# A change to a kernel

A Trainium2 kernel in raw Bass. Each change is traced through the code before it is run; then its result is given, and at the end why.

## The inputs

From the reference program:

~~~python
kernel_name = 'mk_adaln_d2_jaxref_r8_0219d5'
~~~

The reference program's inputs, by name, type and shape:

~~~text
L0_attn_x: float32 [8, 512, 128]
L0_attn_norm1_g: float32 [128]
L0_attn_norm1_b: float32 [128]
L0_attn_qkv_w: float32 [384, 128]
L0_attn_proj_w: float32 [128, 128]
L0_attn_proj_b: float32 [128]
L0_attn_norm2_g: float32 [128]
L0_attn_norm2_b: float32 [128]
L0_attn_fc1_w: float32 [512, 128]
L0_attn_fc1_b: float32 [512]
L0_attn_fc2_w: float32 [128, 512]
L0_attn_fc2_b: float32 [128]
L0_ffn_Wg: float32 [8, 128, 512]
L0_ffn_Wu: float32 [8, 128, 512]
L0_ffn_Wd: float32 [8, 512, 128]
L0_c: float32 [8, 128]
L0_wmod: float32 [128, 768]
L1_attn_Wqkv: float32 [128, 384]
L1_attn_Wout: float32 [128, 128]
L1_attn_head_scales: float32 [8]
L1_attn_head_dirs: float32 [8, 3]
L1_ffn_Wq: float32 [16, 64, 128]
L1_ffn_Wk: float32 [16, 64, 128]
L1_ffn_Wv: float32 [8, 64, 128]
L1_ffn_Ws: float32 [16, 8, 128]
L1_ffn_Wd: float32 [16, 8, 128]
L1_ffn_Wo: float32 [8, 128, 64]
L1_c: float32 [8, 128]
L1_wmod: float32 [128, 768]
~~~

## The kernel

This version passes the check below. Parts that the changes do not touch are left out, as marked.

~~~python
from contextlib import ExitStack
import concourse.bass as bass
from concourse import mybir
F32 = mybir.dt.float32
F32R = mybir.dt.float32r
BF16 = mybir.dt.bfloat16
ALU = mybir.AluOpType
ACT = mybir.ActivationFunctionType
X_AXIS = mybir.AxisListType.X
P = 128
NB = 8
T = 512
NT = T // P
H0, D0 = 16, 8
NJ = 4
NE = 8
H1, D1 = 8, 16
HS, DS = 16, 64
NP = HS // 2
NQ = 8
GROUP = 4
NG = HS // GROUP
TG = 8
OGN = P // TG
HALF = OGN // 2
NBACK = HS // 2 // NJ
QUERIES_AT = (8, 11)
BACK_AT = (13, 5)
MIXED_AT = (9, 10)
RESULT_AT = 12
BUILD_BEFORE = 4
HEAD1_SHARE, FINISH_SHARE = 0.35, 1.6
NPROD = 3
EPS_LN, EPS_ATTN = 1e-5, 1e-6
BIG = 3.0e38
MASKED = -1.0e30
SA0, CA0, GA0, SB0, CB0, GB0, SA1, CA1, GA1, SB1, CB1, GB1 = range(12)
LNS = 6
# ... lines 39 to 41 left out
MARKS = {"load": 1, "attn0": 24, "moe_in": 3, "experts": NE * NJ, "attn1": E1 + 6, "gates": 13,
         "values": NQ * NT + 1}
VALUES_V = [n for n in range(NQ * NT) if n % 4 == 3]
LAST_VALUES_V = [n for n in range(NQ * NT) if n % 2]
def values_v(b):
    return LAST_VALUES_V if isinstance(b[0], int) and sum(b) == NB - 1 else VALUES_V
def by_pool(n, by_v):
    return n - by_vector(n, by_v)
def by_vector(n, by_v):
    return sum(m < n for m in by_v)
def head_steps():
    steps = [("queries", 0), ("queries", 1)]
    for m in range(N2):
        i, h = m // HS, m % HS
        if i < NT - 1 and h in QUERIES_AT:
            steps.append(("queries", 2 * (i + 1) + QUERIES_AT.index(h)))
        if h == BACK_AT[0]:
            steps.append(("back", 2 * i))
        if i >= 1 and h == BACK_AT[1]:
            steps.append(("back", 2 * i - 1))
        if i >= 1 and h in MIXED_AT:
            steps.append(("mixed", 2 * (i - 1) + MIXED_AT.index(h)))
        if i >= 1 and h == RESULT_AT:
            steps.append(("result", i - 1))
        steps.append(("head", m))
    end = len(steps)
    steps += [("rest", 0)] * 5 + [("back", 2 * NT - 1)] + [("rest", 0)] * 4
    steps += [("mixed", 2 * (NT - 1)), ("mixed", 2 * NT - 1), ("rest", 0), ("result", NT - 1)]
    return steps, end
HEAD_STEPS, FINISH_AT = head_steps()
STEP_AT = {step: k for k, step in enumerate(HEAD_STEPS) if step[0] != "rest"}
TURN = [sum(kind != "rest" for kind, _ in HEAD_STEPS[:k + 1]) for k in range(len(HEAD_STEPS))]
NTURNS = TURN[-1]
COPIED = [sum(kind not in ("rest", "result", "back") for kind, _ in HEAD_STEPS[:k + 1]) for k in range(len(HEAD_STEPS))]
NCOPIED = COPIED[-1]
BUILD_AT = {STEP_AT["mixed", 2 * i] - BUILD_BEFORE: i for i in range(NT)}
MARKS["begin"] = BEGIN = 2
MARKS["heads"] = FINISH_AT - BEGIN
CLOSE_AT = STEP_AT["mixed", 2 * (NT - 1)]
MARKS["finish"] = (CLOSE_AT - FINISH_AT + 1) // 2
MARKS["close"] = len(HEAD_STEPS) + 1 - CLOSE_AT
CLOSE_BEHIND, BEGIN_BEHIND = 4, 28
def weight(name, m):
    return HEAD1_SHARE if name == "attn1" and A1 < m <= E1 else FINISH_SHARE if name == "finish" else 1
def mark_of(k):
    return k + 1 if k < BEGIN else k + 1 - BEGIN if k < FINISH_AT else (k - FINISH_AT) // 2 + 1 if k < CLOSE_AT else k + 1 - CLOSE_AT
def step_of(k):
    return (*HEAD_STEPS[k], TURN[k]) if 0 <= k < len(HEAD_STEPS) else ("rest", 0, 0)
def build(nc, a, row_table, out):
    ctx = ExitStack()
    with ctx:
        def sb(name, shape, dt=F32):
            return ctx.enter_context(nc.sbuf_tensor(name, shape, dt))
        def sem(name, per=0):
            s = ctx.enter_context(nc.semaphore(name))
            return s, per
# ... lines 98 to 127 left out
        HQ = HS // NQ
# ... lines 129 to 140 left out
        def part(at, shape):
            n = 1
            for x in shape:
                n *= x
            names = "abcd"[:len(shape)]
            v = arena[:, at:at + n]
            return v if len(shape) == 1 else v.rearrange(f"p ({' '.join(names)}) -> p {' '.join(names)}", **dict(zip(names, shape)))
# ... lines 148 to 192 left out
        mixv = sb("mixv", [P, NT, HS, NE])
        masko = sb("masko", [P, NT, HS, NE])
        maskR = sb("maskR", [P, NT * OGN, NE])
        pv = sb("pv", [P, 2, NE * DS])
        prod = sb("prod", [P, NPROD, HS * NE * DS // NQ])
        vals = sb("vals", [P, NT, HS, DS])
        keys = sb("keys", [P, HS, T], F32R)
        q_high = sb("q_high", [P, 3, HS // 2, P], F32R)
        q_low = sb("q_low", [P, 3, HS // 2, P], F32R)
        nmax = sb("nmax", [P, 2])
        pr = sb("pr", [P, 2, T])
        prT = sb("prT", [P, 3, T])
        oaT = sb("oaT", [P, NP, P])
        den = sb("den", [P, 2, HS])
        rden = sb("rden", [P, 2, HS // 2])
# ... lines 208 to 212 left out
        mask_rows = nc.dram_tensor("mask_rows", (NT * P, HS * NE), F32, kind="Internal").ap()
        out_rows = nc.dram_tensor("out_rows", (NT, P, HS * DS), F32, kind="Internal").ap()
        bank = [ctx.enter_context(nc.psum_tensor(f"bank{i}", [P, T], F32)) for i in range(8)]
        F0, F1, F2, F3, S0, S1, TB, OB = bank
        def tiles(t):
            return t[:, :].rearrange("p (i c) -> p i c", i=NT)
        def wait(eng, s, b, k):
            number, offset = b
            k += offset * s[1]
            assert isinstance(number, int) or s[1] + k > 0, (s[0], offset, k)
            if not (isinstance(number, int) and number * s[1] + k <= 0):
                eng.wait_ge(s[0], number * s[1] + k)
# ... lines 225 to 305 left out
        pv_ps = sem("pv_ps", NT)
        pv_r = sem("pv_r", NT)
        vprod_r = sem("vprod_r", by_pool(NQ * NT, VALUES_V))
        vprod_v = sem("vprod_v", len(VALUES_V))
        vals_r = sem("vals_r", NQ * NT)
        k_ps = sem("k_ps", NP)
        kh_r = sem("kh_r", HS)
        ks_r = sem("ks_r", NP)
        ql_r = sem("ql_r", 2 * NT)
        q_both = sem("q_both", 2 * NT)
        s_ps = sem("s_ps", NTURNS)
        s_out = sem("s_out", NCOPIED)
        nmax_r = sem("nmax_r", N2)
        p_T = sem("p_T", N2)
        pT_r = sem("pT_r", N2)
        hdB_r = sem("hdB_r", 1)
# ... lines 322 to 328 left out
        on_r = sem("on_r", 2 * NT)
# ... lines 330 to 332 left out
        xout_r = sem("xout_r", NT)
# ... lines 334 to 375 left out
        NTURN = len(turns)
        def schedule(stages, work):
            running = {}
            def marks_of(parts):
                return [(name, b, m) for name, b, *some in parts for m in (some[0] if some else range(1, MARKS[name] + 1))]
            def run(name, b, m):
                if name in stages:
                    if m == 1:
                        running[name] = [stages[name](b), 0]
                    stage = running[name]
                    while stage[1] < m:
                        stage[1] = next(stage[0], 10 ** 6)
            for main, beside in work:
                main, beside = marks_of(main), marks_of(beside)
                total = sum(weight(name, m) for name, _, m in beside)
                done = before = 0
                for n, mark in enumerate(main, 1):
                    run(*mark)
                    while done < len(beside) and (before * len(main) < n * total or n == len(main)):
                        before += weight(beside[done][0], beside[done][2])
                        run(*beside[done])
                        done += 1
        FRONT_A = ("load", "attn0", "moe_in")
        FRONT_B = ("attn1", "gates")
        def program(eng, stages):
            def of(names, b, offset=0):
                return [(name, (b, offset)) for name in names]
            def after_heads(b, offset=0):
                return [("finish", (b, offset)), ("values", (b, offset + 1), range(1, CLOSE_BEHIND + 1)), ("close", (b, offset)),
                        ("values", (b, offset + 1), range(CLOSE_BEHIND + 1, BEGIN_BEHIND + 1)), ("begin", (b, offset + 1)),
                        ("values", (b, offset + 1), range(BEGIN_BEHIND + 1, MARKS["values"] + 1))]
# ... lines 407 to 411 left out
                eng.reg_mov(second, b)
                c = eng.snap(second, min_val=1, max_val=NB - 2)
                schedule(stages, [(of(("experts",), c, 1), after_heads(c, -1))])
            last = NB - 1
            schedule(stages, [(of(("heads",), last - 1), of(FRONT_B, last)),
                              (after_heads(last, -1), []), (of(("heads", "finish", "close"), last), [])])
        def queries_of(bank_k, odd):
            return bank_k[DS * odd:DS * odd + DS, :].rearrange("p (a t) -> p a t", a=4)
        def own_half(part, j, odd):
            return part[DS * odd:DS * odd + DS, j % 3, :, :].rearrange("p (a o) t -> p a o t", o=2)[:, :, odd, :]
        def other_half(part, j, odd):
            return part[DS - DS * odd:2 * DS - DS * odd, j % 3, :, :].rearrange("p (a o) t -> p a o t", o=2)[:, :, odd, :]
        def value_piece(n):
            i, q = n // NQ, n % NQ
            return (prod[:, n % NPROD, :].rearrange("p (h d e) -> p h d e", h=HQ, e=NE),
                    pv[:, i % 2, :].rearrange("p (e d) -> p d e", e=NE).unsqueeze(1).to_broadcast([P, HQ, DS, NE]),
                    mixv[:, i, HQ * q:HQ * q + HQ, :].unsqueeze(2).to_broadcast([P, HQ, DS, NE]))
        @block.sync
        def _(sp):
# ... lines 431 to 446 left out
            def expert(b, e):
                wait(sp, down_ps, b, NJ * (e - 1) if e >= 2 else 0)
                sp.dma_start(Wg[:, e % 2, :], a["L0_ffn_Wg"][e, :, :]).then_inc(experts_in[e % 2][0], 16)
                sp.dma_start(Wu[:, e % 2, :], a["L0_ffn_Wu"][e, :, :]).then_inc(experts_in[e % 2][0], 16)
                sp.dma_start(Wd[:, e % 2, :, :], a["L0_ffn_Wd"][e, :, :].rearrange("(j p) c -> p j c", p=P)).then_inc(experts_in[e % 2][0], 16)
            def experts(b):
                for e in range(2, NE):
                    yield NJ * (e - 1) + 2
                    expert(b, e)
                yield MARKS["experts"]
            def load(b):
                wait(sp, x3_r, b, 0)
                sp.dma_start(xin[:, :, :], a["L0_attn_x"][bass.ds(b[0] + b[1], 1), :, :].rearrange("o (i p) c -> p (o i) c", p=P)).then_inc(x_in[0], 16)
                if isinstance(b[0], int) and sum(b) == 0:
                    sp.wait_ge(table_out[0], 16)
                sp.dma_start(rows0[:, :, :].rearrange("p m c -> p (m c)"), row_table[bass.ds(b[0] + b[1], 1), 0:3 * P].to_broadcast([P, 3 * P])).then_inc(x_in[0], 16)
                wait(sp, WoutG_r, b, 0)
                sp.dma_start(rows1a[:, :], row_table[bass.ds(b[0] + b[1], 1), 3 * P:4 * P].to_broadcast([P, P])).then_inc(rows1a_in[0], 16)
                expert(b, 0)
                expert(b, 1)
                yield 1
            def values(b):
                wait(sp, masko_r, b, 1)
                sp.dma_start(mask_rows.rearrange("(i p) c -> p i c", p=P), masko[:, :, :, :].rearrange("p i h e -> p i (h e)")).then_inc(mask_out[0], 16)
                yield CLOSE_BEHIND
                wait(sp, mask_out, b, 16)
                sp.dma_start(maskR[:, :, :], mask_rows.rearrange("(n t) (h e) -> (t h) n e", t=TG, e=NE)).then_inc(mask_in[0], 16)
                yield NQ * NT // 2
                wait(sp, xout_r, b, 0)
                sp.dma_start(rows1b[:, :], row_table[bass.ds(b[0] + b[1], 1), 4 * P:5 * P].to_broadcast([P, P])).then_inc(rows1b_in[0], 16)
                yield MARKS["values"]
            def head_rows(b, i):
                wait(sp, on_r, b, 2 * (i + 1))
                sp.dma_start(out_rows[i, :, :], on[:, :, :].rearrange("p h d -> p (h d)")).then_inc(on_out[0], 16)
                wait(sp, on_out, b, 16 * (i + 1))
                sp.dma_start(onR[:, :, :], out_rows[i, :, :].rearrange("(g t) (h d) -> (t h) g d", t=TG, d=DS)).then_inc(onR_in[0], 16)
            def heads(b):
                for i in range(NT - 1):
                    yield mark_of(STEP_AT["back", 2 * i + 1] + 1)
                    head_rows(b, i)
                yield MARKS["heads"]
            def finish(b):
                yield MARKS["finish"] - 1
                head_rows(b, NT - 1)
                yield MARKS["finish"]
            def close(b):
                yield MARKS["close"] - 1
                wait(sp, xout_r, b, NT)
                sp.dma_start(out[bass.ds(b[0] + b[1], 1), :, :].rearrange("o (i p) c -> p (o i) c", p=P), xout[:, :, :]).then_inc(stored[0], 16)
                yield MARKS["close"]
# ... lines 497 to 518 left out
            def cut(tile, n, size, inner, k):
                view = tile.rearrange("p (n s) -> p n s", n=n)
                g.affine_select(out=view, in_=view, compare_op=ALU.is_ge, fill=0.0, base=0,
                                pattern=[[-size, n], [0, inner]], channel_multiplier=1).then_inc(const_g[0], 1)
                g.wait_ge(const_g[0], k)
                g.affine_select(out=view, in_=view, compare_op=ALU.is_ge, fill=0.0, base=size - 1,
                                pattern=[[size, n], [0, inner]], channel_multiplier=-1).then_inc(const_g[0], 1)
# ... lines 526 to 532 left out
            def rstd_of(b, n):
                wait(g, ln_eps, b, n + 1)
                g.tensor_tensor(rstd[:, :], vareps[:, :], minus_half[:, :], ALU.pow).then_inc(ln_rstd[0], 1)
            def attn0(b):
                rstd_of(b, 0)
                yield 1
                rstd_of(b, 1)
                yield 14
                rstd_of(b, 2)
                wait(g, x2_r, b, 1)
                g.tensor_tensor(x2g, x2[:, :, :], rows0[:, 2:3, :].to_broadcast([P, NT, P]), ALU.mult).then_inc(x2g_r[0], 1)
                wait(g, x2g_r, b, 1)
                wait(g, x_in, b, 32)
                g.tensor_tensor(xg[:, :, :], x2g, xin[:, :, :], ALU.add).then_inc(xg_r[0], 1)
                yield 24
            def moe_in(b):
                rstd_of(b, 3)
                yield 3
# ... lines 551 to 582 left out
            def values(b):
                wait(g, mix_g, b, 3)
                for n in range(NQ * NT):
                    if n not in values_v(b):
                        wait(g, pv_r, b, n // NQ + 1)
                        if n >= NPROD:
                            wait(g, vals_r, b, n - NPROD + 1)
                        g.tensor_tensor(*value_piece(n), ALU.mult).then_inc(vprod_r[0], 1)
                    yield n + 1
            def heads(b):
                wait(g, rows1b_in, b, 16)
                g.tensor_tensor(WoG[:, :, :], WoT[:, :, :], rows1b[0:DS, :].unsqueeze(1).to_broadcast([DS, NE, P]), ALU.mult).then_inc(WoG_r[0], 1)
                yield MARKS["heads"]
# ... lines 596 to 598 left out
        def _(pe):
            def transposes(dst, src, src_tiles=NT):
                for i in range(src_tiles):
                    last = pe.transpose(dst[:, i * P:(i + 1) * P], src(i), ident[:, :])
                return last
# ... lines 604 to 629 left out
            def ln_turn(b, n, dst):
                wait(pe, ln_n, b, n + 1)
                transposes(dst, lambda i: nrm[:, i, :]).then_inc(ln_T[0], 1)
# ... lines 633 to 685 left out
            def moe_in(b):
                yield 2
                ln_turn(b, 3, F1)
                yield 3
# ... lines 690 to 713 left out
            def attn1(b):
# ... lines 715 to 731 left out
                for n in range(N1 + 3):
                    if n < N1:
# ... lines 734 to 740 left out
                        pe.matmul(f[:, 0:w], q1T[:, i * P:(i + 1) * P], k1z[:, h, 0:w], start=True, stop=False, skip_group_check=True)
                        pe.matmul(f[:, w - P:w], ident_bf[:, :], causal_bf[:, :], start=False, stop=True, skip_group_check=True).then_inc(s1_ps[0], 1)
                    if 2 <= n <= N1 + 1:
                        m = n - 2
# ... lines 745 to 772 left out
            def gates(b):
                wait(pe, ln_evac, b, 5)
                wait(pe, x5_r, b, 1)
                for k, f in enumerate((F0, F2)):
                    for i in range(2):
                        t = 2 * k + i
                        last = pe.matmul(f[:, i * 256:(i + 1) * 256], hdT[:, t * P:(t + 1) * P], gatesT[:, :], start=True, stop=True)
                    last.then_inc(gate_ps[0], 1)
                yield MARKS["gates"]
            def values(b):
                wait(pe, pT_r, b, 0)
                wait(pe, oa_r, b, 0)
                for n in range(NQ * NT):
                    if n == 0:
                        for i in range(2):
                            pe.matmul((TB, OB)[i][:, :], hdT[:, i * P:(i + 1) * P], WvT[:, :], start=True, stop=True).then_inc(pv_ps[0], 1)
                    if n % NQ == 0 and n // NQ in (1, 2):
                        i = n // NQ + 1
                        if i == 2:
                            wait(pe, s_out, b, 0)
                            wait(pe, xout_r, b, 0)
                        pe.matmul((S0, S1)[i % 2][:, :], hdT[:, i * P:(i + 1) * P], WvT[:, :], start=True, stop=True).then_inc(pv_ps[0], 1)
                    if n % 4 == 2:
                        p = n // 4
                        if p < 2:
                            wait(pe, hdB_r, b, 1)
                            wait(pe, pv_r, b, p + 1)
                        if p >= 2:
                            wait(pe, ks_r, b, p - 1)
                        pe.matmul((TB, OB)[p % 2][:, :], WkT[:, p * P:(p + 1) * P], hdB[:, :], start=True, stop=True).then_inc(k_ps[0], 1)
                    yield n + 1
            def begin(b):
                wait(pe, pv_r, b, NT)
                yield from steps(b, 0, BEGIN)
            def heads(b):
                wait(pe, ks_r, b, NP)
                yield from steps(b, BEGIN, FINISH_AT)
            def finish(b):
                yield from steps(b, FINISH_AT, CLOSE_AT)
            def close(b):
                yield from steps(b, CLOSE_AT, len(HEAD_STEPS) + 1)
            def steps(b, first, end):
                for k in range(first, end):
                    kind, x, turn = step_of(k)
                    bank_k = (S0, S1)[turn % 2]
                    if kind != "rest" and turn > 2:
                        before = TURN.index(turn - 2)
                        what, y = HEAD_STEPS[before]
                        if what == "result":
                            wait(pe, xout_r, b, y + 1)
                        elif what == "back":
                            wait(pe, on_r, b, y + 1)
                        else:
                            wait(pe, s_out, b, COPIED[before])
                        if what == "queries":
                            wait(pe, ql_r, b, y + 1)
                    if kind == "queries":
                        for p in range(4):
                            last = pe.matmul(bank_k[:, p * P:(p + 1) * P], WqT[:, (4 * (x % 2) + p) * P:(4 * (x % 2) + p + 1) * P], hdB[:, (x // 2) * P:(x // 2 + 1) * P], start=True, stop=True)
                        last.then_inc(s_ps[0], 1)
                    if kind == "head":
                        i, h = x // HS, x % HS
                        j = 2 * i + h // (HS // 2)
                        h2 = h % (HS // 2)
                        if h2 == 0:
                            wait(pe, q_both, b, j + 1)
                        pe.matmul(bank_k[:, :], q_high[:, j % 3, h2, :], keys[:, h, :], start=True, stop=False)
                        pe.matmul(bank_k[:, :], q_low[:, j % 3, h2, :], keys[:, h, :], start=False, stop=True).then_inc(s_ps[0], 1)
                    if kind == "back":
                        wait(pe, oa_r, b, NBACK * (x + 1))
                        for p in range(NJ):
                            last = pe.transpose(bank_k[:, p * P:(p + 1) * P], oaT[:, NJ * (x % 2) + p, :], ident[:, :])
                        last.then_inc(s_ps[0], 1)
                    if kind == "mixed":
                        wait(pe, onR_in, b, 16 * (x // 2 + 1))
                        wait(pe, spread_r, b, x // 2 + 1)
                        for g in range(HALF):
                            n = HALF * (x % 2) + g
                            last = pe.matmul(bank_k[0:DS, g * NE * TG:(g + 1) * NE * TG], onR[:, n, :], spread[:, n, :], start=True, stop=True)
                        last.then_inc(s_ps[0], 1)
                    if kind == "result":
                        wait(pe, s_out, b, COPIED[STEP_AT["mixed", 2 * x + 1]])
                        wait(pe, WoG_r, b, 1)
                        for e in range(NE):
                            last = pe.matmul(bank_k[:, 0:P], ymT[:, e, :], WoG[:, e, :], start=(e == 0), stop=(e == NE - 1))
                        last.then_inc(s_ps[0], 1)
                    kind, m, turn = step_of(k - 2)
                    if kind == "head":
                        wait(pe, s_out, b, COPIED[k - 2])
                        if m >= 1:
                            wait(pe, pT_r, b, m)
                        transposes(TB, lambda j: pr[:, m % 2, j * P:(j + 1) * P]).then_inc(p_T[0], 1)
                    kind, m, turn = step_of(k - 3)
                    if kind == "head" and m % 2:
# ... lines 867 to 884 left out
        def _(s):
# ... lines 886 to 901 left out
            def ln_out(b, n, dst, src, scale, bias):
                wait(s, ln_T, b, n)
                s.activation(dst, src, ACT.Identity, scale=scale, bias=bias).then_inc(ln_evac[0], 1)
# ... lines 905 to 925 left out
            def moe_in(b):
                yield 2
                wait(s, modB_r, b, 1)
                ln_out(b, 3, h1T[:, :], F1[:, :], modB[:, CB0:CB0 + 1], modB[:, SB0:SB0 + 1])
                yield 3
            def experts(b):
                for n in range(NE * NJ):
                    wait(s, gu_g, b, n + 1)
                    if n >= 2:
                        wait(s, act_r, b, n - 1)
                    s.activation(silu[:, n % 2, :], F0[:, :], ACT.Silu).then_inc(silu_r[0], 1)
                    yield n + 1
                yield MARKS["experts"]
            def attn1(b):
# ... lines 940 to 942 left out
                wait(s, qkv1_ps, b, 1)
                s.activation(q1T[:, :], F0[:, :], ACT.Copy).then_inc(q1_r[0], 1)
                wait(s, qkv1_ps, b, 3)
                s.activation(v1[:, :, :, 0:D1], F3[:, :].rearrange("p (i h d) -> p i h d", i=NT, h=H1), ACT.Copy).then_inc(v1_r[0], 1)
                wait(s, k1_r, b, 1)
                for h in range(H1 // 2):
                    s.activation(k1z[:, h, :], k1T, ACT.Copy, scale=head_of16[:, h:h + 1]).then_inc(k1z_r[0][0], 1)
                yield A1
                for n in range(N1 + 2):
                    if n >= 2:
                        m = n - 2
                        w = (m // H1 + 1) * P
                        wait(s, p1_T, b, m + 1)
                        s.activation(p1T[:, m % 2, 0:w], F3[:, 0:w], ACT.Copy).then_inc(p1T_r[0], 1)
                    if n < N1:
                        w = (n // H1 + 1) * P
# ... lines 959 to 964 left out
                wait(s, att1_T, b, 1)
                s.activation(attT[:, :], F0[:, :], ACT.Copy).then_inc(attT1_r[0], 1)
                yield E1 + 5
                wait(s, pv_ps, b, 0)
                ln_out(b, 5, hdT[:, :], F1[:, :], modB[:, CB1:CB1 + 1], modB[:, SB1:SB1 + 1])
                yield MARKS["attn1"]
            def gates(b):
                for k, f in enumerate((F0, F2)):
                    wait(s, gate_ps, b, k + 1)
                    for i in range(2):
                        last = s.activation(gate[:, :, 2 * k + i, :, :].rearrange("p g h e -> p g (h e)"),
                                            f[:, i * 256:(i + 1) * 256].rearrange("p (g c) -> p g c", g=2), ACT.Copy)
                    last.then_inc(gate_r[0], 1)
                yield 7
                wait(s, topk_v, b, 6)
                s.activation(sigd[:, :, :], top[:, :, 0:NT * HS], ACT.Exp, scale=-1.0).then_inc(sig_e[0], 1)
                yield MARKS["gates"]
            def values(b):
                wait(s, vals_r, b, 0)
                for n in range(NQ * NT):
                    if n == 0 or n % NQ == NQ // 2:
                        for i in (0, 1) if n == 0 else (n // NQ + 1,) if 1 <= n // NQ < NT - 1 else ():
                            wait(s, pv_ps, b, i + 1)
                            if i >= 2:
                                wait(s, vals_r, b, NQ * (i - 1))
                            s.activation(pv[:, i % 2, :], (TB, OB, S0, S1)[i][:, :], ACT.Copy).then_inc(pv_r[0], 1)
                    if n % 4 == 3:
                        p = n // 4
                        wait(s, k_ps, b, p + 1)
                        for odd in range(2):
                            r = DS * odd
                            s.activation(keys[r:r + DS, 2 * p + odd, :], (TB, OB)[p % 2][r:r + DS, :], ACT.Copy).then_inc(kh_r[0], 1)
                    if n == 0:
                        wait(s, ql_r, b, 0)
                        s.activation(hdB[:, :], hdT[:, :], ACT.Copy).then_inc(hdB_r[0], 1)
                    if n == NQ * NT // 2:
                        wait(s, stored, b, 0)
                        wait(s, rden_r, b, 0)
                        s.activation(xout[:, :, :], x5[:, :, :], ACT.Copy).then_inc(xcopy_r[0], 1)
                    yield n + 1
            def begin(b):
                yield from steps(b, 0, BEGIN)
            def heads(b):
                yield from steps(b, BEGIN, FINISH_AT)
            def finish(b):
                yield from steps(b, FINISH_AT, CLOSE_AT)
            def close(b):
                yield from steps(b, CLOSE_AT, len(HEAD_STEPS) + 1)
            def steps(b, first, end):
                for k in range(first, end):
                    kind, m, _ = step_of(k - 4)
                    if kind == "head" and m % GROUP == GROUP - 1:
                        c, i = m // GROUP, m // HS
                        wait(s, o_ps, b, c + 1)
                        s.activation(oaT[:, GROUP // 2 * (c % NG):GROUP // 2 * (c % NG + 1), :].rearrange("p h q -> p (h q)"), OB[:, 0:GROUP // 2 * P], ACT.Copy).then_inc(oa_r[0], 1)
                    kind, m, _ = step_of(k - 2)
                    if kind == "head":
                        wait(s, p_T, b, m + 1)
                        s.activation(prT[:, m % 3, :], TB[:, :], ACT.Copy).then_inc(pT_r[0], 1)
                    kind, x, _ = step_of(k - 2)
                    if kind == "queries":
                        wait(s, ql_r, b, x + 1)
                        for part in (q_high, q_low):
                            for odd in range(2):
                                last = s.activation(other_half(part, x, odd), own_half(part, x, odd), ACT.Copy)
                        last.then_inc(q_both[0], 1)
                    kind, x, turn = step_of(k)
                    bank_k = (S0, S1)[turn % 2]
                    if kind == "queries":
                        wait(s, s_ps, b, turn)
                        for odd in range(2):
                            last = s.activation(own_half(q_high, x, odd), queries_of(bank_k, odd), ACT.Copy)
                        last.then_inc(s_out[0], 1)
                    if kind == "head":
                        wait(s, nmax_r, b, x + 1)
                        if x >= 2:
                            wait(s, p_T, b, x - 1)
                        i, h = x // HS, x % HS
                        if h == 0 and i >= 2:
                            wait(s, rden_r, b, 2 * (i - 1))
                        s.activation(pr[:, x % 2, :], bank_k[:, :], ACT.Exp, bias=nmax[:, x % 2:x % 2 + 1], accum_out=den[:, i % 2, h:h + 1]).then_inc(s_out[0], 1)
                    if kind == "mixed":
                        wait(s, s_ps, b, turn)
                        if x % 2 == 0 and x:
                            wait(s, xout_r, b, x // 2)
                        to = ymT[:, :, P // 2 * (x % 2):P // 2 * (x % 2 + 1)].rearrange("d e (g t) -> d g e t", t=TG)
                        of = bank_k[0:DS, :].rearrange("d (g e t) -> d g e t", g=HALF, e=NE)
                        s.activation(to, of, ACT.Copy).then_inc(s_out[0], 1)
                    if k + 1 == end or mark_of(k + 1) > mark_of(k):
                        yield mark_of(k)
# ... lines 1055 to 1058 left out
        def _(v):
# ... lines 1060 to 1098 left out
            def floor_gate(g, s, w, k):
                v.tensor_scalar(s, g, 0.0, 2.0, ALU.is_ge, ALU.mult).then_inc(setup_v[0], 1)
                v.wait_ge(setup_v[0], k + 1)
                v.tensor_scalar(s, s, -1.0, None, ALU.add).then_inc(setup_v[0], 1)
                v.wait_ge(setup_v[0], k + 2)
                v.tensor_tensor(w, g, s, ALU.mult).then_inc(setup_v[0], 1)
                v.wait_ge(setup_v[0], k + 3)
                v.tensor_scalar(w, w, 0.25, None, ALU.max).then_inc(setup_v[0], 1)
                v.wait_ge(setup_v[0], k + 4)
                v.tensor_tensor(g, w, s, ALU.mult).then_inc(setup_v[0], 1)
                v.wait_ge(setup_v[0], k + 5)
# ... lines 1110 to 1123 left out
            def stats_of(b, n, src):
                for i in range(NT):
                    last = v.bn_stats(stats[:, i, :], src[:, i, :])
                last.then_inc(ln_stats[0], 1)
                wait(v, ln_stats, b, n + 1)
                v.memset(pause[:, :], 0.0)
                for i in range(NT):
                    last = v.bn_aggr(mv[:, i, :], stats[:, i, :])
                last.then_inc(ln_mv[0], 1)
                wait(v, ln_mv, b, n + 1)
                v.tensor_scalar(vareps[:, :], mv[:, :, 1], EPS_LN, None, ALU.add).then_inc(ln_eps[0], 1)
            def norm_of(b, n, src):
                wait(v, ln_rstd, b, n + 1)
                for i in range(NT):
                    last = v.tensor_scalar(nrm[:, i, :], src[:, i, :], mv[:, i, 0:1], rstd[:, i:i + 1], ALU.subtract, ALU.mult)
                last.then_inc(ln_n[0], 1)
# ... lines 1140 to 1203 left out
            def moe_in(b):
                wait(v, ln_evac, b, 0)
                v.tensor_scalar(modB[:, :], mod[:, bass.ds(b[0] + b[1], 1), :].rearrange("p o m -> p (o m)"), 1.0, None, ALU.mult).then_inc(modB_r[0], 1)
                wait(v, x3_r, b, 1)
                stats_of(b, 3, x3)
                yield 1
                norm_of(b, 3, x3)
                yield 3
            def experts(b):
                for n in range(NE * NJ):
                    wait(v, silu_r, b, n + 1)
                    wait(v, gu_u, b, n + 1)
                    if n >= 3:
                        wait(v, down_ps, b, n - 2)
                    v.tensor_tensor(act[:, n % 3, :], (F2, F3)[n % 2][:, :], silu[:, n % 2, :], ALU.mult).then_inc(act_r[0], 1)
                    yield n + 1
            def attn1(b):
# ... lines 1221 to 1234 left out
                for n in range(N1 + 3):
# ... lines 1236 to 1239 left out
                    if n < N1:
                        w = (n // H1 + 1) * P
                        wait(v, s1_ps, b, n + 1)
                        if n >= 2:
                            wait(v, p1_r, b, n - 1)
                        v.tensor_reduce(nmax1[:, n % 2:n % 2 + 1], (F0, F2)[n % 2][:, 0:w], X_AXIS, ALU.max, negate=True).then_inc(nmax1_r[0], 1)
                    yield A1 + 1 + n
                wait(v, o1_ps, b, NT)
# ... lines 1248 to 1262 left out
            def gates(b):
# ... lines 1264 to 1266 left out
                def wide(t):
                    return t.unsqueeze(2).to_broadcast([P, n, NE])
                wait(v, gate_r, b, 2)
                v.tensor_reduce(top[:, 0, :], g, X_AXIS, ALU.max).then_inc(topk_v[0], 1)
                for r in range(2):
                    one = (oh1, oh2)[r]
# ... lines 1273 to 1278 left out
                    wait(v, topk_g, b, r + 1)
                    v.tensor_reduce(pick[:, :], cand, X_AXIS, ALU.max).then_inc(topk_v[0], 1)
                    yield 4 + 6 * r
                    wait(v, topk_v, b, k + 3)
                    v.tensor_tensor(one, cand, wide(pick[:, :]), ALU.is_equal).then_inc(topk_v[0], 1)
                    yield 5 + 6 * r
                    if r == 0:
# ... lines 1286 to 1288 left out
                        wait(v, topk_v, b, 5)
                        v.tensor_reduce(top[:, 1, :], g, X_AXIS, ALU.max).then_inc(topk_v[0], 1)
                        yield 7
                wait(v, sig_e, b, 1)
# ... lines 1293 to 1297 left out
                wait(v, mask_in, b, 0)
                v.tensor_tensor(masko[:, :, :, :].rearrange("p i h e -> p (i h) e"), oh1[:, half:n, :], oh2[:, half:n, :], ALU.add).then_inc(masko_r[0], 1)
                yield MARKS["gates"]
            def values(b):
                wait(v, mix_g, b, 3)
                wait(v, oa_r, b, 0)
                for n in range(NQ * NT + 1):
# ... lines 1305 to 1309 left out
                    if n >= 1:
                        m = n - 1
                        i, q = m // NQ, m % NQ
                        if m not in values_v(b):
                            wait(v, vprod_r, b, by_pool(m + 1, values_v(b)))
                        else:
                            wait(v, vprod_v, b, by_vector(m + 1, values_v(b)))
                        v.tensor_reduce(vals[:, i, HQ * q:HQ * q + HQ, :], prod[:, m % NPROD, :].rearrange("p (h d e) -> p h d e", h=HQ, e=NE), X_AXIS, ALU.add).then_inc(vals_r[0], 1)
                    if n % 4 == 3:
                        p = n // 4
                        for odd in range(2):
                            r = DS * odd
                            wait(v, kh_r, b, 2 * p + odd + 1)
                            last = v.tensor_tensor(keys[DS - r:2 * DS - r, 2 * p + odd, :], (TB, OB)[p % 2][r:r + DS, :], keys[r:r + DS, 2 * p + odd, :], ALU.subtract)
                        last.then_inc(ks_r[0], 1)
                    yield n + 1
            def begin(b):
                yield from steps(b, 0, BEGIN)
            def heads(b):
                wait(v, xcopy_r, b, 1)
                yield from steps(b, BEGIN, FINISH_AT)
            def finish(b):
                yield from steps(b, FINISH_AT, CLOSE_AT)
            def close(b):
                yield from steps(b, CLOSE_AT, len(HEAD_STEPS) + 1)
            def steps(b, first, end):
                for k in range(first, end):
                    kind, m, _ = step_of(k - 1)
                    if kind == "result":
                        wait(v, s_ps, b, TURN[k - 1])
                        v.tensor_tensor(xout[:, m, :], (S0, S1)[TURN[k - 1] % 2][:, 0:P], xout[:, m, :], ALU.add).then_inc(xout_r[0], 1)
                    kind, m, turn = step_of(k)
                    if kind == "head":
                        wait(v, s_ps, b, turn)
                        if m >= 2:
                            wait(v, s_out, b, COPIED[STEP_AT["head", m - 2]])
                        v.tensor_reduce(nmax[:, m % 2:m % 2 + 1], (S0, S1)[turn % 2][:, :], X_AXIS, ALU.max, negate=True).then_inc(nmax_r[0], 1)
                    kind, m, turn = step_of(k - 1)
                    if kind == "queries":
                        wait(v, s_out, b, COPIED[k - 1])
                        for odd in range(2):
                            last = v.tensor_tensor(own_half(q_low, m, odd), queries_of((S0, S1)[turn % 2], odd), own_half(q_high, m, odd), ALU.subtract)
                        last.then_inc(ql_r[0], 1)
                    kind, m, turn = step_of(k - 1)
                    if kind == "back":
                        half = slice(HS // 2 * (m % 2), HS // 2 * (m % 2) + HS // 2)
                        wait(v, s_out, b, COPIED[STEP_AT["head", HS // 2 * (m + 1) - 1]])
                        v.reciprocal(rden[:, m % 2, :], den[:, m // 2 % 2, half]).then_inc(rden_r[0], 1)
                        wait(v, rden_r, b, m + 1)
                        wait(v, s_ps, b, turn)
                        v.tensor_tensor(on[:, half, :], (S0, S1)[turn % 2][:, :].rearrange("p (h d) -> p h d", d=DS), rden[:, m % 2, :].unsqueeze(2).to_broadcast([P, HS // 2, DS]), ALU.mult).then_inc(on_r[0], 1)
                    if k in BUILD_AT:
                        i = BUILD_AT[k]
                        wait(v, mask_in, b, 16)
                        if i:
                            wait(v, s_ps, b, TURN[STEP_AT["mixed", 2 * i - 1]])
                        v.tensor_tensor(spread[:, :, :].rearrange("p g (e t) -> p (g e) t", t=TG),
                                        maskR[:, OGN * i:OGN * i + OGN, :].rearrange("p g e -> p (g e)").unsqueeze(2).to_broadcast([P, OGN * NE, TG]),
                                        head_of16[:, :].unsqueeze(1).to_broadcast([P, OGN * NE, TG]), ALU.mult).then_inc(spread_r[0], 1)
                    if k + 1 == end or mark_of(k + 1) > mark_of(k):
                        yield mark_of(k)
# ... lines 1371 to 1373 left out
NAMES = ['L0_attn_x', 'L0_attn_norm1_g', 'L0_attn_norm1_b', 'L0_attn_qkv_w', 'L0_attn_proj_w', 'L0_attn_proj_b',
# ... lines 1375 to 1378 left out
def kernel(**inputs):
# ... lines 1380 to 1385 left out
    for name in NAMES:
        x = _np.ascontiguousarray(inputs[name])
        arrays[f"in_{name}"] = x
        aps[name] = nc.dram_tensor(f"in_{name}", x.shape, _mybir.dt.from_np(x.dtype), kind="ExternalInput").ap()
    out = nc.dram_tensor("out_0", (NB, T, P), F32, kind="ExternalOutput").ap()
    row_table = nc.dram_tensor("row_table", (NB, 5 * P), F32, kind="Internal").ap()
# ... lines 1392 to 1395 left out
~~~

## The check

Each version is built for the chip and then run in the instruction-level simulator with its race detector on. The run must end, and the outputs must be finite and agree with the reference within bounds. A version can fail by a data race, a semaphore race, a deadlock, NaN or inf, wrong values, a read of memory that it has not written, or a refusal by the build. The simulator fills memory that was never written with NaN and refuses most reads of bytes that still belong to an earlier tile.

## Change 1, to the kernel above

~~~diff
--- before.py
+++ after.py
@@ -24,9 +24,9 @@
 OGN = P // TG
 HALF = OGN // 2
 NBACK = HS // 2 // NJ
-QUERIES_AT = (8, 11)
-BACK_AT = (13, 5)
-MIXED_AT = (9, 10)
+QUERIES_AT = (4, 8)
+BACK_AT = (14, 6)
+MIXED_AT = 10
 RESULT_AT = 12
 BUILD_BEFORE = 4
 HEAD1_SHARE, FINISH_SHARE = 0.35, 1.6
@@ -59,8 +59,8 @@
             steps.append(("back", 2 * i))
         if i >= 1 and h == BACK_AT[1]:
             steps.append(("back", 2 * i - 1))
-        if i >= 1 and h in MIXED_AT:
-            steps.append(("mixed", 2 * (i - 1) + MIXED_AT.index(h)))
+        if i >= 1 and h == MIXED_AT:
+            steps += [("mixed", 2 * (i - 1)), ("mixed", 2 * i - 1)]
         if i >= 1 and h == RESULT_AT:
             steps.append(("result", i - 1))
         steps.append(("head", m))
@@ -196,9 +196,8 @@
         pv = sb("pv", [P, 2, NE * DS])
         prod = sb("prod", [P, NPROD, HS * NE * DS // NQ])
         vals = sb("vals", [P, NT, HS, DS])
-        keys = sb("keys", [P, HS, T], F32R)
-        q_high = sb("q_high", [P, 3, HS // 2, P], F32R)
-        q_low = sb("q_low", [P, 3, HS // 2, P], F32R)
+        keys = sb("keys", [P, NP, T])
+        qs = sb("qs", [P, 3, NP // 2, P])
         nmax = sb("nmax", [P, 2])
         pr = sb("pr", [P, 2, T])
         prT = sb("prT", [P, 3, T])
@@ -309,10 +308,7 @@
         vprod_v = sem("vprod_v", len(VALUES_V))
         vals_r = sem("vals_r", NQ * NT)
         k_ps = sem("k_ps", NP)
-        kh_r = sem("kh_r", HS)
-        ks_r = sem("ks_r", NP)
-        ql_r = sem("ql_r", 2 * NT)
-        q_both = sem("q_both", 2 * NT)
+        keys_r = sem("keys_r", NP)
         s_ps = sem("s_ps", NTURNS)
         s_out = sem("s_out", NCOPIED)
         nmax_r = sem("nmax_r", N2)
@@ -415,12 +411,6 @@
             last = NB - 1
             schedule(stages, [(of(("heads",), last - 1), of(FRONT_B, last)),
                               (after_heads(last, -1), []), (of(("heads", "finish", "close"), last), [])])
-        def queries_of(bank_k, odd):
-            return bank_k[DS * odd:DS * odd + DS, :].rearrange("p (a t) -> p a t", a=4)
-        def own_half(part, j, odd):
-            return part[DS * odd:DS * odd + DS, j % 3, :, :].rearrange("p (a o) t -> p a o t", o=2)[:, :, odd, :]
-        def other_half(part, j, odd):
-            return part[DS - DS * odd:2 * DS - DS * odd, j % 3, :, :].rearrange("p (a o) t -> p a o t", o=2)[:, :, odd, :]
         def value_piece(n):
             i, q = n // NQ, n % NQ
             return (prod[:, n % NPROD, :].rearrange("p (h d e) -> p h d e", h=HQ, e=NE),
@@ -798,46 +788,50 @@
                             wait(pe, hdB_r, b, 1)
                             wait(pe, pv_r, b, p + 1)
                         if p >= 2:
-                            wait(pe, ks_r, b, p - 1)
+                            wait(pe, keys_r, b, p - 1)
                         pe.matmul((TB, OB)[p % 2][:, :], WkT[:, p * P:(p + 1) * P], hdB[:, :], start=True, stop=True).then_inc(k_ps[0], 1)
                     yield n + 1
             def begin(b):
                 wait(pe, pv_r, b, NT)
                 yield from steps(b, 0, BEGIN)
             def heads(b):
-                wait(pe, ks_r, b, NP)
+                wait(pe, keys_r, b, NP)
                 yield from steps(b, BEGIN, FINISH_AT)
             def finish(b):
                 yield from steps(b, FINISH_AT, CLOSE_AT)
             def close(b):
                 yield from steps(b, CLOSE_AT, len(HEAD_STEPS) + 1)
+            def free(b, turn):
+                if turn > 2:
+                    before = TURN.index(turn - 2)
+                    what, y = HEAD_STEPS[before]
+                    if what == "result":
+                        wait(pe, xout_r, b, y + 1)
+                    elif what == "back":
+                        wait(pe, on_r, b, y + 1)
+                    else:
+                        wait(pe, s_out, b, COPIED[before])
             def steps(b, first, end):
                 for k in range(first, end):
                     kind, x, turn = step_of(k)
                     bank_k = (S0, S1)[turn % 2]
-                    if kind != "rest" and turn > 2:
-                        before = TURN.index(turn - 2)
-                        what, y = HEAD_STEPS[before]
-                        if what == "result":
-                            wait(pe, xout_r, b, y + 1)
-                        elif what == "back":
-                            wait(pe, on_r, b, y + 1)
-                        else:
-                            wait(pe, s_out, b, COPIED[before])
-                        if what == "queries":
-                            wait(pe, ql_r, b, y + 1)
+                    if kind == "head":
+                        for odd in range(0 if x % 2 else 2):
+                            free(b, turn + odd)
+                    elif kind != "rest":
+                        free(b, turn)
                     if kind == "queries":
                         for p in range(4):
                             last = pe.matmul(bank_k[:, p * P:(p + 1) * P], WqT[:, (4 * (x % 2) + p) * P:(4 * (x % 2) + p + 1) * P], hdB[:, (x // 2) * P:(x // 2 + 1) * P], start=True, stop=True)
                         last.then_inc(s_ps[0], 1)
-                    if kind == "head":
-                        i, h = x // HS, x % HS
-                        j = 2 * i + h // (HS // 2)
-                        h2 = h % (HS // 2)
-                        if h2 == 0:
-                            wait(pe, q_both, b, j + 1)
-                        pe.matmul(bank_k[:, :], q_high[:, j % 3, h2, :], keys[:, h, :], start=True, stop=False)
-                        pe.matmul(bank_k[:, :], q_low[:, j % 3, h2, :], keys[:, h, :], start=False, stop=True).then_inc(s_ps[0], 1)
+                    if kind == "head" and x % 2 == 0:
+                        i, p = x // HS, x % HS // 2
+                        j, r = 2 * i + p // (NP // 2), p % (NP // 2)
+                        if r == 0:
+                            wait(pe, s_out, b, COPIED[STEP_AT["queries", j]])
+                        for odd in range(2):
+                            half = slice(DS * odd, DS * odd + DS)
+                            pe.matmul((S0, S1)[(turn + odd) % 2][:, :], qs[half, j % 3, r, :], keys[half, p, :], start=True, stop=True).then_inc(s_ps[0], 1)
                     if kind == "back":
                         wait(pe, oa_r, b, NBACK * (x + 1))
                         for p in range(NJ):
@@ -991,11 +985,9 @@
                     if n % 4 == 3:
                         p = n // 4
                         wait(s, k_ps, b, p + 1)
-                        for odd in range(2):
-                            r = DS * odd
-                            s.activation(keys[r:r + DS, 2 * p + odd, :], (TB, OB)[p % 2][r:r + DS, :], ACT.Copy).then_inc(kh_r[0], 1)
+                        s.activation(keys[:, p, :], (TB, OB)[p % 2][:, :], ACT.Copy).then_inc(keys_r[0], 1)
                     if n == 0:
-                        wait(s, ql_r, b, 0)
+                        wait(s, s_ps, b, 0)
                         s.activation(hdB[:, :], hdT[:, :], ACT.Copy).then_inc(hdB_r[0], 1)
                     if n == NQ * NT // 2:
                         wait(s, stored, b, 0)
@@ -1021,20 +1013,11 @@
                     if kind == "head":
                         wait(s, p_T, b, m + 1)
                         s.activation(prT[:, m % 3, :], TB[:, :], ACT.Copy).then_inc(pT_r[0], 1)
-                    kind, x, _ = step_of(k - 2)
-                    if kind == "queries":
-                        wait(s, ql_r, b, x + 1)
-                        for part in (q_high, q_low):
-                            for odd in range(2):
-                                last = s.activation(other_half(part, x, odd), own_half(part, x, odd), ACT.Copy)
-                        last.then_inc(q_both[0], 1)
                     kind, x, turn = step_of(k)
                     bank_k = (S0, S1)[turn % 2]
                     if kind == "queries":
                         wait(s, s_ps, b, turn)
-                        for odd in range(2):
-                            last = s.activation(own_half(q_high, x, odd), queries_of(bank_k, odd), ACT.Copy)
-                        last.then_inc(s_out[0], 1)
+                        s.activation(qs[:, x % 3, :, :].rearrange("p a t -> p (a t)"), bank_k[:, :], ACT.Copy).then_inc(s_out[0], 1)
                     if kind == "head":
                         wait(s, nmax_r, b, x + 1)
                         if x >= 2:
@@ -1315,13 +1298,6 @@
                         else:
                             wait(v, vprod_v, b, by_vector(m + 1, values_v(b)))
                         v.tensor_reduce(vals[:, i, HQ * q:HQ * q + HQ, :], prod[:, m % NPROD, :].rearrange("p (h d e) -> p h d e", h=HQ, e=NE), X_AXIS, ALU.add).then_inc(vals_r[0], 1)
-                    if n % 4 == 3:
-                        p = n // 4
-                        for odd in range(2):
-                            r = DS * odd
-                            wait(v, kh_r, b, 2 * p + odd + 1)
-                            last = v.tensor_tensor(keys[DS - r:2 * DS - r, 2 * p + odd, :], (TB, OB)[p % 2][r:r + DS, :], keys[r:r + DS, 2 * p + odd, :], ALU.subtract)
-                        last.then_inc(ks_r[0], 1)
                     yield n + 1
             def begin(b):
                 yield from steps(b, 0, BEGIN)
@@ -1338,18 +1314,6 @@
                     if kind == "result":
                         wait(v, s_ps, b, TURN[k - 1])
                         v.tensor_tensor(xout[:, m, :], (S0, S1)[TURN[k - 1] % 2][:, 0:P], xout[:, m, :], ALU.add).then_inc(xout_r[0], 1)
-                    kind, m, turn = step_of(k)
-                    if kind == "head":
-                        wait(v, s_ps, b, turn)
-                        if m >= 2:
-                            wait(v, s_out, b, COPIED[STEP_AT["head", m - 2]])
-                        v.tensor_reduce(nmax[:, m % 2:m % 2 + 1], (S0, S1)[turn % 2][:, :], X_AXIS, ALU.max, negate=True).then_inc(nmax_r[0], 1)
-                    kind, m, turn = step_of(k - 1)
-                    if kind == "queries":
-                        wait(v, s_out, b, COPIED[k - 1])
-                        for odd in range(2):
-                            last = v.tensor_tensor(own_half(q_low, m, odd), queries_of((S0, S1)[turn % 2], odd), own_half(q_high, m, odd), ALU.subtract)
-                        last.then_inc(ql_r[0], 1)
                     kind, m, turn = step_of(k - 1)
                     if kind == "back":
                         half = slice(HS // 2 * (m % 2), HS // 2 * (m % 2) + HS // 2)
@@ -1358,6 +1322,12 @@
                         wait(v, rden_r, b, m + 1)
                         wait(v, s_ps, b, turn)
                         v.tensor_tensor(on[:, half, :], (S0, S1)[turn % 2][:, :].rearrange("p (h d) -> p h d", d=DS), rden[:, m % 2, :].unsqueeze(2).to_broadcast([P, HS // 2, DS]), ALU.mult).then_inc(on_r[0], 1)
+                    kind, m, turn = step_of(k)
+                    if kind == "head":
+                        wait(v, s_ps, b, turn)
+                        if m >= 2:
+                            wait(v, s_out, b, COPIED[STEP_AT["head", m - 2]])
+                        v.tensor_reduce(nmax[:, m % 2:m % 2 + 1], (S0, S1)[turn % 2][:, :], X_AXIS, ALU.max, negate=True).then_inc(nmax_r[0], 1)
                     if k in BUILD_AT:
                         i = BUILD_AT[k]
                         wait(v, mask_in, b, 16)
~~~

### Trace

1. The diff, hunk by hunk.
 - Constants: `QUERIES_AT` (4, 8), `BACK_AT` (14, 6), `MIXED_AT` = 10. `head_steps` puts both mixed steps together before head 10.
 - Buffers: `keys` becomes [P, 8, 512] F32. `q_high`/`q_low` become `qs` [P, 3, 4, 128] F32.
 - Semaphores: `kh_r`, `ks_r`, `ql_r`, `q_both` go; `keys_r` (8 per batch) arrives.
 - PE: waits on `keys_r`; a helper `free`; the even head step issues two K=64 matmuls into S0 and S1.
 - ACT: one key copy per piece, the `hdB` guard moves from `ql_r` to `s_ps`, the q split becomes one copy.
 - DVE: key and query residues removed; the head reduction moves behind the `back` work.

2. Are head 2p and head 2p+1 always adjacent turns? Every insertion position (4, 8, 14, 6, 10, 12) is even, so steps are inserted only in front of even heads. Heads 2p and 2p+1 take turns t and t+1 and opposite banks. PE increments `s_ps` to t and t+1 at the even step and none at the odd one, so ACT and DVE waits on `turn` still name the right matmul.

3. Does `free(b, turn + 1)` ask for something that comes later? It asks for the consumer of turn t-1, the step just in front.
 - Head 0: turns 3 and 4, so `s_out` 1 and 2, the two query copies in `begin`. Both are met.
 - Head 6 of tile 1: the step in front is `back` 1, so `on_r` ≥ 2. DVE does that at its step k, and the moved block now places it before the reduction that waits for head 6's `s_ps`. The move removes that cycle.
 - Head 12 of tile 1: the step in front is `result`, so `xout_r`; DVE does this first in step k.
 - Plain head x: `s_out` of head x-1. Its exp waits `p_T` ≥ x-2, whose transposes PE issued by step k-1. No cycle here.

4. Is `qs` slot j % 3 overwritten early? Queries 2i+2 (tile i, h = 4) replaces slot 2i-1, read last by tile i-1, heads 8 to 15. Queries 2i+3 (h = 8) replaces slot 2i, read by heads 0 to 7, whose last pair issued at h = 6. ACT waits `s_ps` ≥ turn, and the Trainium skill's TensorE page states that matmuls complete in program order, so the old readers are done. The reader side is `wait(pe, s_out, b, COPIED[STEP_AT["queries", j]])` at r == 0.

5. Do the values and operands match? Old head 2a+odd took rows 64·odd of piece a; now `qs[half, j % 3, r, :]` and `keys[half, p, :]` take the same rows with p = h // 2 and r = p % 4. Both operands are F32, start at partition 0 or 64, and the output is 512 columns, one bank. The two row tiles write different banks, which the PSUM page's collision rule permits.

6. Key staging: PE piece p ≥ 2 waits `keys_r` ≥ p-1, the ACT copy out of the same TB/OB bank for p-2. Since DVE no longer reads those banks, that copy is the only reader. ACT writes `keys` after `k_ps`, which follows the earlier batch's head matmuls on PE. In order.

7. Mixed and build: in tile 1 `spread` is built four steps ahead of mixed 0, at head 7, with no earlier user in its own batch; in tile 2 the build waits for the `s_ps` turn of mixed 1. `on` is rewritten by `back` at h = 14, after mixed at h = 10 has waited `onR_in`. The order holds.

8. The remaining hunk is the `hdB` guard on ACT at n == 0 of `values(b)`: `wait(s, s_ps, b, 0)`. What does this demand? `s_ps = sem("s_ps", NTURNS)`, so the wait is `s_ps` ≥ b·NTURNS: every turn of the previous batches, not only the queries. The removed `ql_r` count covered queries alone, all of which lie within `begin` and `heads`.

9. Where do the last turns of the previous batch stand in program order? `CLOSE_AT = STEP_AT["mixed", 2 * (NT - 1)]`, so mixed 6, mixed 7 and result 3 belong to `close`: three of the NTURNS turns. `after_heads` orders `finish` of the older batch, `values` marks 1 to `CLOSE_BEHIND` = 4 of the newer, then `close` of the older. `schedule` runs main marks in list order; mark 1 of `values` executes n = 0, up to `yield n + 1`. ACT's queue therefore holds finish(B-1), values(B) n = 0 to 3, close(B-1), with the new wait at n = 0.

10. Follow batch B ≥ 1. After finish(B-1), `s_ps` stands at B·NTURNS - 3. ACT at n = 0 copies `pv` pieces 0 and 1, then blocks for B·NTURNS, so `hdB_r` is not incremented. PE runs values n = 0 and 1, then at n = 2 (p = 0) meets `wait(pe, hdB_r, b, 1)` and blocks ahead of its own close(B-1). The three missing `s_ps` increments stand behind that wait in PE's queue.

11. Could another queue break the ring? Only PE increments `s_ps`, and only ACT increments `hdB_r`. Even without the `hdB_r` wait, result 3 waits for `s_out` of mixed 7, which ACT produces in its `close`, behind the blocked wait. Batch 0 is spared, since `wait` skips a zero count.

12. Is it reached despite the left-out lines of `program`? The printed tail runs `after_heads(last, -1)` with last = 7, placing values(7) n = 0 before close(6); the printed loop body uses the same order. The other full-count waits in `values`, such as `wait(pe, s_out, b, 0)`, stand at n = 16, after `close`, consistent with this reading.

13. Weighing: pairing, slot reuse, operands and bank freeing close. The `s_ps` guard makes ACT wait for turns that PE can issue only after ACT proceeds, on every schedule. The forecast is a deadlock at the first batch boundary that uses `after_heads`.

Verdict before the run: it deadlocks (chance of passing: 3 in 100).

### Result

The version deadlocked.

~~~text
DeadlockException: Deadlock detected!
simulate(): machine quiescent with 7 timeline(s) still parked — deadlock:
  Core 0: ACT waits for PE, PE waits for ACT.
  The program has branches, so an instruction said to be still to come may never run.
  Core 0: ACT is stuck at I-8059 (Activation, kernel.py:991): s_ps (Sem190) is 89 and must be >= 92. PE I-1832 (Matmult, kernel.py:834) adds 1 on each pass of its loop, and PE is stuck in that loop at I-12320; 273 more instructions would add to it.
  Core 0: PE is stuck at I-12320 (FusedRegOps, just before kernel.py:792): hdB_r (Sem195) is 1 and must be >= 2. ACT I-8059 (Activation, kernel.py:991) would add 1, but ACT is stuck at it; 1 more instruction would add to it.
  Core 0: DVE is stuck at I-11145 (EventSemaphore, just before kernel.py:1201): silu_r (Sem149) is 70 and must be >= 71. ACT I-8008 (Activation, kernel.py:930) adds 1 on each pass of its loop, and ACT is stuck in that loop at I-8059; 31 more instructions would add to it.
  Core 0: SP is stuck at I-237 (DMACopy, kernel.py:439): down_ps (Sem151) is 69 and must be >= 72. PE I-3776 (Matmult, kernel.py:700) adds 1 on each pass of its loop, and PE is stuck in that loop at I-12320; 31 more instructions would add to it.
  Core 0: PL is stuck at I-601 (TensorTensor, kernel.py:580): vals_r (Sem187) is 32 and must be >= 34. DVE I-11152 (TensorReduce, kernel.py:1300) would add 1, but comes 3 instructions after I-11145, where DVE is stuck; 63 more instructions would add to it.
~~~

## Trying a fix

Steps 8 to 10 found it: ACT's `wait(s, s_ps, b, 0)` sees 89 of 92, and PE awaits `hdB_r` 2 before issuing the missing three. The guard needs only the previous batch's last `hdB` reader, queries 7, whose turn is 55.

~~~diff
--- before.py
+++ after.py
@@ -988,5 +988,5 @@
                         s.activation(keys[:, p, :], (TB, OB)[p % 2][:, :], ACT.Copy).then_inc(keys_r[0], 1)
                     if n == 0:
-                        wait(s, s_ps, b, 0)
+                        wait(s, s_ps, b, TURN[STEP_AT["queries", 2 * NT - 1]] - NTURNS)
                         s.activation(hdB[:, :], hdT[:, :], ACT.Copy).then_inc(hdB_r[0], 1)
                     if n == NQ * NT // 2:
~~~

The count becomes 92(b-1) + 55, reached within `heads` of the previous batch, so ACT can pass before `close`. PE issues its matmuls in order, so the key readers of `hdB` are covered too. Batch 0 is still skipped, and with a register batch the assertion sees 92 - 37 = 55. The main risk is a second fault beyond the first boundary or a wrong result that the early stop hid; the printed pairing and slot reuse look sound. Chance of passing: 88 in 100.

The patched version passed the check.

The run confirms that the moved count ends the deadlock; the patched version was not run on a chip. The patch cures the fault and keeps the single query copy, the paired heads and the overlap of `values` with the older `close`. The new wait adds no real order: ACT's own copy of queries 7, earlier in its queue, already waited for that turn. No printed place shows the same slip.

## Why change 1 failed

The rule comes from the code: a wait must not need increments queued behind what it blocks.

Before the change, the guard counted `ql_r`, whose last increment of a batch falls in `heads`, ahead of the newer batch's `values`. The older queries' reads of `hdB` are also ordered by ACT's own `wait(s, s_ps, b, turn)` in its query copies, and the older key matmuls by its `k_ps` waits.

A chip would hang too: the ring is in the semaphore program itself, and the Trainium skill's page on debugging hangs names unsatisfiable semaphore waits as a cause.

The trace in hindsight. The forecast was right, by the real cause. Steps 8 to 10 decided it.

One step is false. Step 12: "The other full-count waits in `values`, such as `wait(pe, s_out, b, 0)`, stand at n = 16". That wait fires where `n // NQ + 1` is 2, at n = 8, still after `close`. Others, such as `wait(pe, oa_r, b, 0)`, stand at the start of `values`; their last increments fall in the older batch's `finish` or earlier, ahead of them.

Step 12 also met the left-out lines of `program`; the first result settles that the ring is reached, and the patched version passed with that order of the stages unchanged.

To carry over. When a guard is moved to a semaphore that counts more kinds of work, find where the last increments that its count needs are issued and check that, in the interleaved program order, none of them lies behind the wait or behind what the wait holds back.
